# Uniform 64-row steps, and the top MLP of each finished chunk spread as pieces over later steps

A Trainium2 kernel in raw Bass, reviewed for correctness before it was run.

## The reference

~~~python
import numpy as np
import jax
import jax.numpy as jnp
def _softmax(x, axis=-1):
    return jax.nn.softmax(x, axis=axis)
def _gelu(x):
    return jax.nn.gelu(x, approximate=True)
def _silu(x):
    return jax.nn.silu(x)
def _sigmoid(x):
    return jax.nn.sigmoid(x)
def _layernorm(x, axis=-1, eps=1e-05):
    m = jnp.mean(x, axis=axis, keepdims=True)
    v = jnp.var(x, axis=axis, keepdims=True)
    return (x - m) / jnp.sqrt(v + eps)
def _scatter_add(tgt, idx, src, axis=0):
    return tgt.at[idx].add(src)
def _segment_sum(src, seg, n):
    return jax.ops.segment_sum(src, seg, n)
kernel_name = 'mk_dlrm_tower_d1_rec_r8_dcca1a'
def setup_inputs(seed: int=0):
    np.random.seed(seed)
    _w = jnp.asarray
    def _rec_inputs():
        import jax
        import jax.numpy as jnp
        _tk = jax.random.key(seed)
        dense_ctx = jax.random.normal(jax.random.fold_in(_tk, 190), (1024, 16), jnp.float32)
        ids = jnp.stack([jax.random.randint(jax.random.fold_in(_tk, 200 + f), (1024,), 0, v, jnp.int32) for f, v in enumerate([12500, 1250, 12500, 125000, 12500, 1250, 1250, 1000, 1000, 1250, 12500, 12500, 125000, 125000, 1250, 12500, 12500, 125000, 1250, 1000, 1000, 125000, 125000, 125000, 125000, 1000, 12500, 125000, 12500, 1250, 125000, 1000])], axis=1)
        tbl_0 = 0.05 * jax.random.normal(jax.random.fold_in(_tk, 500 + 0), (12500, 16), jnp.float32)
        tbl_1 = 0.05 * jax.random.normal(jax.random.fold_in(_tk, 500 + 1), (1250, 16), jnp.float32)
        tbl_2 = 0.05 * jax.random.normal(jax.random.fold_in(_tk, 500 + 2), (12500, 16), jnp.float32)
        tbl_3 = 0.05 * jax.random.normal(jax.random.fold_in(_tk, 500 + 3), (125000, 16), jnp.float32)
        tbl_4 = 0.05 * jax.random.normal(jax.random.fold_in(_tk, 500 + 4), (12500, 16), jnp.float32)
        tbl_5 = 0.05 * jax.random.normal(jax.random.fold_in(_tk, 500 + 5), (1250, 16), jnp.float32)
        tbl_6 = 0.05 * jax.random.normal(jax.random.fold_in(_tk, 500 + 6), (1250, 16), jnp.float32)
        tbl_7 = 0.05 * jax.random.normal(jax.random.fold_in(_tk, 500 + 7), (1000, 16), jnp.float32)
        tbl_8 = 0.05 * jax.random.normal(jax.random.fold_in(_tk, 500 + 8), (1000, 16), jnp.float32)
        tbl_9 = 0.05 * jax.random.normal(jax.random.fold_in(_tk, 500 + 9), (1250, 16), jnp.float32)
        tbl_10 = 0.05 * jax.random.normal(jax.random.fold_in(_tk, 500 + 10), (12500, 16), jnp.float32)
        tbl_11 = 0.05 * jax.random.normal(jax.random.fold_in(_tk, 500 + 11), (12500, 16), jnp.float32)
        tbl_12 = 0.05 * jax.random.normal(jax.random.fold_in(_tk, 500 + 12), (125000, 16), jnp.float32)
        tbl_13 = 0.05 * jax.random.normal(jax.random.fold_in(_tk, 500 + 13), (125000, 16), jnp.float32)
        tbl_14 = 0.05 * jax.random.normal(jax.random.fold_in(_tk, 500 + 14), (1250, 16), jnp.float32)
        tbl_15 = 0.05 * jax.random.normal(jax.random.fold_in(_tk, 500 + 15), (12500, 16), jnp.float32)
        tbl_16 = 0.05 * jax.random.normal(jax.random.fold_in(_tk, 500 + 16), (12500, 16), jnp.float32)
        tbl_17 = 0.05 * jax.random.normal(jax.random.fold_in(_tk, 500 + 17), (125000, 16), jnp.float32)
        tbl_18 = 0.05 * jax.random.normal(jax.random.fold_in(_tk, 500 + 18), (1250, 16), jnp.float32)
        tbl_19 = 0.05 * jax.random.normal(jax.random.fold_in(_tk, 500 + 19), (1000, 16), jnp.float32)
        tbl_20 = 0.05 * jax.random.normal(jax.random.fold_in(_tk, 500 + 20), (1000, 16), jnp.float32)
        tbl_21 = 0.05 * jax.random.normal(jax.random.fold_in(_tk, 500 + 21), (125000, 16), jnp.float32)
        tbl_22 = 0.05 * jax.random.normal(jax.random.fold_in(_tk, 500 + 22), (125000, 16), jnp.float32)
        tbl_23 = 0.05 * jax.random.normal(jax.random.fold_in(_tk, 500 + 23), (125000, 16), jnp.float32)
        tbl_24 = 0.05 * jax.random.normal(jax.random.fold_in(_tk, 500 + 24), (125000, 16), jnp.float32)
        tbl_25 = 0.05 * jax.random.normal(jax.random.fold_in(_tk, 500 + 25), (1000, 16), jnp.float32)
        tbl_26 = 0.05 * jax.random.normal(jax.random.fold_in(_tk, 500 + 26), (12500, 16), jnp.float32)
        tbl_27 = 0.05 * jax.random.normal(jax.random.fold_in(_tk, 500 + 27), (125000, 16), jnp.float32)
        tbl_28 = 0.05 * jax.random.normal(jax.random.fold_in(_tk, 500 + 28), (12500, 16), jnp.float32)
        tbl_29 = 0.05 * jax.random.normal(jax.random.fold_in(_tk, 500 + 29), (1250, 16), jnp.float32)
        tbl_30 = 0.05 * jax.random.normal(jax.random.fold_in(_tk, 500 + 30), (125000, 16), jnp.float32)
        tbl_31 = 0.05 * jax.random.normal(jax.random.fold_in(_tk, 500 + 31), (1000, 16), jnp.float32)
        _rk = jax.random.fold_in(_tk, 7)
        W_top1 = 0.0693375 * jax.random.normal(jax.random.fold_in(_tk, 801), (208, 512), jnp.float32)
        W_top2 = 0.0441942 * jax.random.normal(jax.random.fold_in(_tk, 802), (512, 256), jnp.float32)
        W_top3 = 0.0625 * jax.random.normal(jax.random.fold_in(_tk, 803), (256, 1), jnp.float32)
        b_top1 = jnp.zeros((512,), jnp.float32)
        b_top2 = jnp.zeros((256,), jnp.float32)
        return (dense_ctx, ids, tbl_0, tbl_1, tbl_2, tbl_3, tbl_4, tbl_5, tbl_6, tbl_7, tbl_8, tbl_9, tbl_10, tbl_11, tbl_12, tbl_13, tbl_14, tbl_15, tbl_16, tbl_17, tbl_18, tbl_19, tbl_20, tbl_21, tbl_22, tbl_23, tbl_24, tbl_25, tbl_26, tbl_27, tbl_28, tbl_29, tbl_30, tbl_31, W_top1, b_top1, W_top2, b_top2, W_top3)
    dense_ctx, ids, tbl_0, tbl_1, tbl_2, tbl_3, tbl_4, tbl_5, tbl_6, tbl_7, tbl_8, tbl_9, tbl_10, tbl_11, tbl_12, tbl_13, tbl_14, tbl_15, tbl_16, tbl_17, tbl_18, tbl_19, tbl_20, tbl_21, tbl_22, tbl_23, tbl_24, tbl_25, tbl_26, tbl_27, tbl_28, tbl_29, tbl_30, tbl_31, W_top1, b_top1, W_top2, b_top2, W_top3 = _rec_inputs()
    def _L0_rec_setup():
        import jax, jax.numpy as jnp
        import numpy as np
        B, M, D = (2048, 32, 16)
        LAYERS = [64, 64, 64]
        key = jax.random.key(seed)
        ks = jax.random.split(key, 4)
        inp = {'embeddings': jax.random.normal(ks[0], (B, M, D), dtype=jnp.float32)}
        hk_1 = M
        for i, hk in enumerate(LAYERS):
            scale = (2.0 / (M * hk_1 + hk)) ** 0.5
            inp[f'W{i}'] = jax.random.normal(ks[i + 1], (M, hk_1, hk), dtype=jnp.float32) * scale
            hk_1 = hk
        return inp
    _L0_rec_all = _L0_rec_setup()
    _L0_rec_in = {k: v for k, v in _L0_rec_all.items() if k in ('W0', 'W1', 'W2')}
    del _L0_rec_all
    return {'dense_ctx': dense_ctx, 'ids': ids, 'tbl_0': tbl_0, 'tbl_1': tbl_1, 'tbl_2': tbl_2, 'tbl_3': tbl_3, 'tbl_4': tbl_4, 'tbl_5': tbl_5, 'tbl_6': tbl_6, 'tbl_7': tbl_7, 'tbl_8': tbl_8, 'tbl_9': tbl_9, 'tbl_10': tbl_10, 'tbl_11': tbl_11, 'tbl_12': tbl_12, 'tbl_13': tbl_13, 'tbl_14': tbl_14, 'tbl_15': tbl_15, 'tbl_16': tbl_16, 'tbl_17': tbl_17, 'tbl_18': tbl_18, 'tbl_19': tbl_19, 'tbl_20': tbl_20, 'tbl_21': tbl_21, 'tbl_22': tbl_22, 'tbl_23': tbl_23, 'tbl_24': tbl_24, 'tbl_25': tbl_25, 'tbl_26': tbl_26, 'tbl_27': tbl_27, 'tbl_28': tbl_28, 'tbl_29': tbl_29, 'tbl_30': tbl_30, 'tbl_31': tbl_31, 'W_top1': W_top1, 'b_top1': b_top1, 'W_top2': W_top2, 'b_top2': b_top2, 'W_top3': W_top3, 'L0_rec_W0': _L0_rec_in['W0'], 'L0_rec_W1': _L0_rec_in['W1'], 'L0_rec_W2': _L0_rec_in['W2']}
def reference(dense_ctx, ids, tbl_0, tbl_1, tbl_2, tbl_3, tbl_4, tbl_5, tbl_6, tbl_7, tbl_8, tbl_9, tbl_10, tbl_11, tbl_12, tbl_13, tbl_14, tbl_15, tbl_16, tbl_17, tbl_18, tbl_19, tbl_20, tbl_21, tbl_22, tbl_23, tbl_24, tbl_25, tbl_26, tbl_27, tbl_28, tbl_29, tbl_30, tbl_31, W_top1, b_top1, W_top2, b_top2, W_top3, L0_rec_W0, L0_rec_W1, L0_rec_W2):
    import jax
    import jax.numpy as jnp
    def _L0_rec_ref(embeddings, W0, W1, W2):
        import jax, jax.numpy as jnp
        import numpy as np
        B, M, D = (2048, 32, 16)
        LAYERS = [64, 64, 64]
        x0 = embeddings
        xk = x0
        outs = []
        for W in (W0, W1, W2):
            xk = jax.nn.relu(jnp.einsum('bmd,bhd,mhk->bkd', x0, xk, W))
            outs.append(jnp.sum(xk, axis=2))
        return jnp.concatenate(outs, axis=1)
    e = jnp.stack([tbl_0[ids[:, 0]], tbl_1[ids[:, 1]], tbl_2[ids[:, 2]], tbl_3[ids[:, 3]], tbl_4[ids[:, 4]], tbl_5[ids[:, 5]], tbl_6[ids[:, 6]], tbl_7[ids[:, 7]], tbl_8[ids[:, 8]], tbl_9[ids[:, 9]], tbl_10[ids[:, 10]], tbl_11[ids[:, 11]], tbl_12[ids[:, 12]], tbl_13[ids[:, 13]], tbl_14[ids[:, 14]], tbl_15[ids[:, 15]], tbl_16[ids[:, 16]], tbl_17[ids[:, 17]], tbl_18[ids[:, 18]], tbl_19[ids[:, 19]], tbl_20[ids[:, 20]], tbl_21[ids[:, 21]], tbl_22[ids[:, 22]], tbl_23[ids[:, 23]], tbl_24[ids[:, 24]], tbl_25[ids[:, 25]], tbl_26[ids[:, 26]], tbl_27[ids[:, 27]], tbl_28[ids[:, 28]], tbl_29[ids[:, 29]], tbl_30[ids[:, 30]], tbl_31[ids[:, 31]]], axis=1)
    z = _L0_rec_ref(e, L0_rec_W0, L0_rec_W1, L0_rec_W2)
    z = z.reshape(z.shape[0], -1)
    h = jnp.concatenate([z, dense_ctx], axis=1)
    h = jnp.maximum(h @ W_top1 + b_top1, 0.0)
    h = jnp.maximum(h @ W_top2 + b_top2, 0.0)
    y = h @ W_top3
    return y
_drawn_inputs = setup_inputs
def setup_inputs(seed=0):
    import zlib
    import numpy as np
    out = dict(_drawn_inputs(seed))
    spreads = {'b_top1': (0.0, 2.0), 'b_top2': (0.0, 0.8)}
    factors = {'tbl_0': 8.0,
     'tbl_1': 8.0,
     'tbl_2': 8.0,
     'tbl_3': 8.0,
     'tbl_4': 8.0,
     'tbl_5': 8.0,
     'tbl_6': 8.0,
     'tbl_7': 8.0,
     'tbl_8': 8.0,
     'tbl_9': 8.0,
     'tbl_10': 8.0,
     'tbl_11': 8.0,
     'tbl_12': 8.0,
     'tbl_13': 8.0,
     'tbl_14': 8.0,
     'tbl_15': 8.0,
     'tbl_16': 8.0,
     'tbl_17': 8.0,
     'tbl_18': 8.0,
     'tbl_19': 8.0,
     'tbl_20': 8.0,
     'tbl_21': 8.0,
     'tbl_22': 8.0,
     'tbl_23': 8.0,
     'tbl_24': 8.0,
     'tbl_25': 8.0,
     'tbl_26': 8.0,
     'tbl_27': 8.0,
     'tbl_28': 8.0,
     'tbl_29': 8.0,
     'tbl_30': 8.0,
     'tbl_31': 8.0,
     'L0_rec_W0': 3.626,
     'L0_rec_W1': 8.0,
     'L0_rec_W2': 8.0,
     'dense_ctx': 7.609}
    for name, (base, spread) in spreads.items():
        noise = np.random.default_rng([zlib.crc32(name.encode()), seed]).standard_normal(out[name].shape)
        drawn = base * np.exp(spread * noise) if base else spread * noise
        out[name] = jnp.asarray(drawn.astype(out[name].dtype))
    for name, factor in factors.items():
        out[name] = (out[name] * factor).astype(out[name].dtype)
    return out
~~~

## The kernel before

This version passed the check below.

~~~python
from contextlib import ExitStack
import concourse.bass as bass
from concourse import mybir
F32 = mybir.dt.float32
I32 = mybir.dt.int32
ALU = mybir.AluOpType
ACT = mybir.ActivationFunctionType
AX_X = mybir.AxisListType.X
P = 128
BATCH = 1024
FIELDS = 32
DIM = 16
MAPS = 64
DENSE = 16
HID1, HID2 = 512, 256
ROWS = [12500, 1250, 12500, 125000, 12500, 1250, 1250, 1000, 1000, 1250, 12500, 12500, 125000, 125000, 1250,
        12500, 12500, 125000, 1250, 1000, 1000, 125000, 125000, 125000, 125000, 1000, 12500, 125000, 12500,
        1250, 125000, 1000]
COLS = BATCH * DIM
HALF = 512
PAIR = 2 * HALF
ROWS_OF = [32, 32] + [64] * 15
STEPS = len(ROWS_OF)
FIRST_ROW = [sum(ROWS_OF[:s]) for s in range(STEPS + 1)]
QUART = P // FIELDS
GATHERS_OF = [n // QUART for n in ROWS_OF]
GATHERS = max(GATHERS_OF)
TILES = FIELDS * MAPS // P
SHIFT = [13, 14, 15, 16] + list(range(1, 13))
LOW = 4
GROUP = 2
X0_ROWS = FIELDS + max(SHIFT)
SLOTS = 24
RING = 4
POOL_RING = 4
POOL_OF = {0: (0, 0), STEPS - 2: (5, 4), STEPS - 1: (5, 4)}
POOL_COUNT = [POOL_OF.get(s, (3, 3)) for s in range(STEPS)]
POOL_BEFORE = {0: [], 3: [2, 3, 5], 4: [2, 3, 4, 5], 5: [2, 3, 4, 5, 5]}
GATHERS_AFTER = {1: [1, 1, 8], 2: [1, 1, 4]}
def columns(s):
    return slice(DIM * FIRST_ROW[s], DIM * FIRST_ROW[s + 1])
def width(s):
    return DIM * ROWS_OF[s]
def half(s):
    return width(s) // 2
def pool_tiles(s, l):
    return list(range(TILES - POOL_COUNT[s][l - 1], TILES)) if l else []
def groups_of(s, l):
    tiles = list(range(TILES - POOL_COUNT[s][l - 1])) if l else list(range(LOW))
    return [tiles[i:i + GROUP] for i in range(0, len(tiles), GROUP)]
STAGES = [(0, 0)] + [x for s in range(STEPS) for x in ((s, 1), (s + 1, 0), (s, 2)) if x[0] < STEPS]
NUMBER = {x: n for n, x in enumerate(STAGES)}
def before(x):
    return sum(len(groups_of(*y)) for y in STAGES[:NUMBER[x]])
def after(x):
    return before(x) + len(groups_of(*x))
def pool_before(x):
    return sum(len(pool_tiles(*y)) for y in STAGES[:NUMBER[x]])
def pool_after(x):
    return pool_before(x) + len(pool_tiles(*x))
LAST = STEPS - 1
CHUNKS = [(0, 5), (5, 9), (9, 13), (13, 16), (16, 17)]
FINAL = len(CHUNKS) - 1
TURN = {end: c for c, (_, end) in enumerate(CHUNKS[:FINAL])}
CHUNK_ROWS = [FIRST_ROW[end] - FIRST_ROW[a] for a, end in CHUNKS]
CHUNK_B = max(CHUNK_ROWS)
def runs(c):
    a, end = CHUNKS[c]
    cuts = [a] + [s for s in range(a + 1, end) if ROWS_OF[s] != ROWS_OF[s - 1]] + [end]
    return list(zip(cuts, cuts[1:]))
def inputs_after(c):
    return sum(2 * 3 * len(runs(i)) for i in range(c + 1)) - (2 if c == FINAL else 0)
H1_TILES, H2_TILES = HID1 // P, HID2 // P
BANKS_OF_CHUNK = 4
PIECES_OF_CHUNK = H1_TILES + H2_TILES + 1
def summed2_after(s):
    return FIRST_ROW[min(s + 1, LAST)] // 2 + (1 if s == LAST else 0)
def slot(s, j):
    return (TILES * s + j) % SLOTS
def cin_tower_kernel(nc, table, ids, id_offset, dense_t, w0_a, w0_b, w0_sq, w1, w2,
                     wt1_a, wt1_b, bt1, wt2, bt2, wt3, x0_rows, out):
    with ExitStack() as ctx:
        def sb(name, shape, dt=F32):
            return ctx.enter_context(nc.sbuf_tensor(name, shape, dt))
        def psum(name, shape):
            return ctx.enter_context(nc.psum_tensor(name, shape, F32))
        def sem(name):
            return ctx.enter_context(nc.semaphore(name))
        ids_sb = sb("ids_sb", [P, BATCH // QUART], I32)
        off_sb = sb("off_sb", [P, 1], I32)
        row_sb = sb("row_sb", [P, BATCH // QUART], I32)
        emb = sb("emb", [P, 2, GATHERS * DIM])
        w0s_sb = sb("w0s_sb", [P, LOW, MAPS])
        wsq_sb = sb("wsq_sb", [P, MAPS])
        w1_sb = sb("w1_sb", [P, TILES, MAPS])
        w2_sb = sb("w2_sb", [P, TILES, MAPS])
        x0g = sb("x0g", [P, PAIR])
        x0bc = sb("x0bc", [P, SLOTS, PAIR])
        prod = sb("prod", [P, RING, GROUP, PAIR])
        squares = sb("squares", [P, PAIR])
        pool_prod = sb("pool_prod", [P, POOL_RING, PAIR])
        x1_sb = sb("x1_sb", [P, PAIR])
        x2_sb = sb("x2_sb", [P, PAIR])
        relu = sb("relu", [P, 3, HALF])
        z = sb("z", [P, 3, BATCH // 2])
        zt_a = sb("zt_a", [P, CHUNK_B])
        zt_b = sb("zt_b", [MAPS + DENSE, BATCH])
        wt1a_sb = sb("wt1a_sb", [P, HID1])
        wt1b_sb = sb("wt1b_sb", [MAPS + DENSE, HID1])
        wt2_sb = sb("wt2_sb", [P, H1_TILES, HID2])
        h1 = sb("h1", [P, H1_TILES, CHUNK_B])
        h2 = sb("h2", [P, H2_TILES, CHUNK_B])
        y_sb = sb("y_sb", [1, CHUNK_B])
        wt3_sb = sb("wt3_sb", [P, HID2 // P])
        bt1_sb = sb("bt1_sb", [P, HID1 // P])
        bt2_sb = sb("bt2_sb", [P, HID2 // P])
        w0a_in = pool_prod[:, 0, 0:LOW * MAPS].rearrange("p (t k) -> p t k", k=MAPS)
        w0b_in = pool_prod[:, 1, 0:LOW * MAPS].rearrange("p (t k) -> p t k", k=MAPS)
        wsq_in = pool_prod[:, 2, 0:MAPS]
        y_ps = [psum(f"y{i}_ps", [P, HALF]) for i in range(2)]
        x1_ps = psum("x1_ps", [P, 2, HALF])
        x2_ps = psum("x2_ps", [P, 2, HALF])
        x0g_ps = psum("x0g_ps", [P, 2, HALF])
        final_ps = [x0g_ps[:, 0, :], x0g_ps[:, 1, :], x1_ps[:, 0, :], x1_ps[:, 1, :]]
        ids_in = sem("ids_in")
        weights_in = sem("weights_in")
        mlp_in = sem("mlp_in")
        rows_done = sem("rows_done")
        gathered = [sem(f"gathered{i}") for i in range(2)]
        scratch_out = [sem(f"scratch_out{i}") for i in range(2)]
        x0g_in = sem("x0g_in")
        bc_in = [sem(f"bc_in{g}") for g in range(TILES // GROUP)]
        w0_ready = sem("w0_ready")
        x0g_placed = sem("x0g_placed")
        squared = sem("squared")
        squares_used = sem("squares_used")
        products = sem("products")
        products_used = sem("products_used")
        pool_products = sem("pool_products")
        pool_products_used = sem("pool_products_used")
        spread_done = [sem(f"spread{l}_done") for l in range(2)]
        copied = [sem(f"copied{l}") for l in range(2)]
        relu_done = [sem(f"relu{l}_done") for l in range(3)]
        summed = [sem(f"summed{l}") for l in range(3)]
        zt_ready = sem("zt_ready")
        zt_last = sem("zt_last")
        mlp_mm = sem("mlp_mm")
        mlp_act = sem("mlp_act")
        stored = sem("stored")
        def y_bank(x):
            return y_ps[NUMBER[x] % 2]
        block = ctx.enter_context(nc.Block())
        @block.sync
        def _(sp):
            def store_rows(s):
                turn, cols = s % 2, columns(s)
                sp.wait_ge(gathered[turn], 16 * sum(GATHERS_OF[turn:s + 1:2]))
                for a, b in ((0, FIELDS), (FIELDS, X0_ROWS)):
                    sp.dma_start(x0_rows[a:b, cols].rearrange("f (q c) -> f q c", q=QUART),
                                 emb[0:QUART * (b - a), turn, 0:DIM * GATHERS_OF[s]]).then_inc(scratch_out[turn], 16)
            def load_x0g(s):
                if s > 0:
                    sp.wait_ge(x0g_placed, s)
                    sp.wait_ge(squared, s)
                rows = bass.AP(x0_rows.tensor, DIM * FIRST_ROW[s],
                               [[COLS, FIELDS], [QUART * COLS, QUART], [1, width(s)]])
                sp.dma_start(x0g[:, 0:width(s)], rows).then_inc(x0g_in, 16)
            def wait_free(k):
                s, j = divmod(k, TILES)
                if j in pool_tiles(s, 2):
                    sp.wait_ge(pool_products, pool_before((s, 2)) + pool_tiles(s, 2).index(j) + 1)
                else:
                    sp.wait_ge(products, before((s, 2)) + j // GROUP + 1)
            def load_tiles(s):
                for j in range(TILES):
                    k = TILES * s + j
                    if k >= SLOTS:
                        wait_free(k - SLOTS)
                    rows = x0_rows[SHIFT[j]:SHIFT[j] + FIELDS, columns(s)].unsqueeze(1).to_broadcast(
                        [FIELDS, QUART, width(s)])
                    sp.dma_start(x0bc[:, slot(s, j), 0:width(s)], rows).then_inc(bc_in[j // GROUP], 16)
            sp.dma_start(ids_sb[:], ids).then_inc(ids_in, 16)
            sp.dma_start(off_sb[:], id_offset).then_inc(ids_in, 16)
            for dst, src in ((w0a_in, w0_a), (w0b_in, w0_b), (wsq_in, w0_sq), (w1_sb[:], w1), (w2_sb[:], w2)):
                sp.dma_start(dst, src).then_inc(weights_in, 16)
            for s in range(STEPS):
                store_rows(s)
                sp.wait_ge(scratch_out[s % 2], 32 * (s // 2 + 1))
                load_x0g(s)
                load_tiles(s)
                if s == 1:
                    for dst, src in ((wt1a_sb[:], wt1_a), (wt1b_sb[:], wt1_b), (wt2_sb[:], wt2), (wt3_sb[:], wt3),
                                     (bt1_sb[:], bt1), (bt2_sb[:], bt2), (zt_b[MAPS:, :], dense_t)):
                        sp.dma_start(dst, src).then_inc(mlp_in, 16)
            sp.wait_ge(stored, 16 * len(CHUNKS))
        @block.gpsimd
        def _(pool):
            def gather(s, a, b):
                turn = s % 2
                if a == 0 and s >= 2:
                    pool.wait_ge(scratch_out[turn], 32 * (s // 2))
                for n in range(a, b):
                    at = FIRST_ROW[s] // QUART + n
                    pool.indirect_dma_start(emb[:, turn, DIM * n:DIM * (n + 1)], None, table,
                                            bass.IndirectOffsetOnAxis(row_sb[:, at:at + 1], 0)
                                            ).then_inc(gathered[turn], 16)
            def layer(s, l, x):
                if not pool_tiles(s, l):
                    return
                gathers = GATHERS_AFTER[l]
                done = 0 if l == 1 else sum(GATHERS_AFTER[1])
                pool.wait_ge(copied[l - 1], 4 * (s + 1))
                for k, j in enumerate(pool_tiles(s, l)):
                    pool.wait_ge(bc_in[j // GROUP], 32 * (s + 1))
                    n = pool_before((s, l)) + k
                    if n >= POOL_RING:
                        pool.wait_ge(pool_products_used, n - POOL_RING + 1)
                    pool.tensor_tensor(pool_prod[:, n % POOL_RING, 0:width(s)], x0bc[:, slot(s, j), 0:width(s)],
                                       x[:, 0:width(s)], ALU.mult).then_inc(pool_products, 1)
                    if s + 2 < STEPS:
                        gather(s + 2, done, done + gathers[k])
                        done += gathers[k]
            pool.wait_ge(ids_in, 32)
            for cols in (slice(0, GATHERS_OF[0]), slice(GATHERS_OF[0], BATCH // QUART)):
                pool.tensor_tensor(row_sb[:, cols], ids_sb[:, cols],
                                   off_sb[:].to_broadcast([P, cols.stop - cols.start]), ALU.add).then_inc(rows_done, 1)
            pool.wait_ge(rows_done, 1)
            gather(0, 0, GATHERS_OF[0])
            pool.wait_ge(rows_done, 2)
            gather(1, 0, GATHERS_OF[1])
            gather(2, 0, GATHERS_OF[2])
            pool.wait_ge(w0_ready, 2)
            for s in range(STEPS):
                layer(s, 1, x1_sb)
                layer(s, 2, x2_sb)
        @block.vector
        def _(dve):
            def product(s, n, group, x, h=None):
                if n >= RING and h != 1:
                    dve.wait_ge(products_used, n - RING + 1)
                at, count = slot(s, group[0]), len(group)
                halves = slice(0, 2) if h is None else slice(h, h + 1)
                out, left = (t.rearrange("p t (h c) -> p t h c", h=2)[:, :, halves, :]
                             for t in (prod[:, n % RING, 0:count, 0:width(s)], x0bc[:, at:at + count, 0:width(s)]))
                right = x[:, halves, 0:half(s)].unsqueeze(1).to_broadcast(list(left.shape))
                made = dve.tensor_tensor(out, left, right, ALU.mult)
                if h != 0:
                    made.then_inc(products, 1)
            def layer0(s):
                dve.wait_ge(x0g_placed, s + 1)
                for g, group in enumerate(groups_of(s, 0)):
                    dve.wait_ge(bc_in[g], 32 * (s + 1))
                    product(s, before((s, 0)) + g, group, x0g_ps)
            def layer(s, l, x):
                for g, group in enumerate(groups_of(s, l)):
                    if l == 1:
                        dve.wait_ge(bc_in[g], 32 * (s + 1))
                    n = before((s, l)) + g
                    if g == 0:
                        for h in range(2):
                            dve.wait_ge(spread_done[l - 1], 4 * s + 2 * h + 2)
                            product(s, n, group, x, h)
                    else:
                        product(s, n, group, x)
            def sums(s, l):
                if l == 2:
                    dve.wait_ge(relu_done[2], summed2_after(LAST))
                else:
                    dve.wait_ge(relu_done[l], s + 1)
                dve.tensor_reduce(z[:, l, FIRST_ROW[s] // 2:FIRST_ROW[s + 1] // 2],
                                  relu[:, l, 0:half(s)].rearrange("p (b d) -> p b d", d=DIM), AX_X,
                                  ALU.add).then_inc(summed[l], 1)
            def last_input():
                dve.wait_ge(summed[2], 1)
                for h in range(2):
                    rows = ROWS_OF[LAST] // 2
                    at = FIRST_ROW[LAST] + rows * h
                    dve.tensor_copy(zt_b[0:MAPS, at:at + rows],
                                    z[MAPS * h:MAPS * (h + 1), 2, FIRST_ROW[LAST] // 2:]).then_inc(zt_last, 1)
            dve.wait_ge(weights_in, 16 * 5)
            dve.tensor_tensor(w0s_sb[:], w0a_in, w0b_in, ALU.add).then_inc(w0_ready, 1)
            dve.tensor_scalar(wsq_sb[:], wsq_in, 1.0 / QUART, None, ALU.mult).then_inc(w0_ready, 1)
            layer0(0)
            for s in range(STEPS):
                layer(s, 1, x1_ps)
                if s < LAST:
                    layer0(s + 1)
                sums(s, 0)
                layer(s, 2, x2_ps)
                sums(s, 1)
            sums(LAST, 2)
            last_input()
        @block.scalar
        def _(act):
            def place_x0g(s):
                act.wait_ge(x0g_in, 16 * (s + 1))
                if s > 0:
                    act.wait_ge(products, after((s - 1, 0)))
                act.activation(x0g_ps[:, :, 0:half(s)], x0g[:, 0:width(s)].rearrange("p (h c) -> p h c", h=2),
                               ACT.Copy).then_inc(x0g_placed, 1)
            def square(s):
                if s > 0:
                    act.wait_ge(squares_used, s)
                act.activation(squares[:, 0:width(s)], x0g[:, 0:width(s)], ACT.Square).then_inc(squared, 1)
            def finish(s, l, x=None, x_sb=None):
                ps = y_bank((s, l))
                act.wait_ge(products_used, after((s, l)))
                if x is not None:
                    for h in range(2):
                        for copy in range(2):
                            act.activation(x[MAPS * copy:MAPS * (copy + 1), h, 0:half(s)],
                                           ps[MAPS * h:MAPS * (h + 1), 0:half(s)], ACT.Relu
                                           ).then_inc(spread_done[l], 1)
                if l == 2 and s < LAST:
                    for b in range(ROWS_OF[s] // 2):
                        cols, at = slice(DIM * b, DIM * (b + 1)), FIRST_ROW[s] // 2 + b
                        act.activation(relu[:, l, cols], ps[:, cols], ACT.Relu,
                                       accum_out=z[:, l, at:at + 1]).then_inc(relu_done[l], 1)
                    return
                if s > 0 and l < 2:
                    act.wait_ge(summed[l], s)
                act.activation(relu[:, l, 0:half(s)], ps[:, 0:half(s)], ACT.Relu).then_inc(relu_done[l], 1)
                if x is not None:
                    act.wait_ge(relu_done[l], s + 1)
                    for h in range(2):
                        for copy in range(2):
                            act.activation(x_sb[MAPS * copy:MAPS * (copy + 1), half(s) * h:half(s) * (h + 1)],
                                           relu[MAPS * h:MAPS * (h + 1), l, 0:half(s)], ACT.Copy
                                           ).then_inc(copied[l], 1)
            def mlp_input(c, layers):
                first = FIRST_ROW[CHUNKS[c][0]]
                for l in layers:
                    if l == 2:
                        act.wait_ge(relu_done[2], summed2_after(CHUNKS[c][1] - 1))
                    else:
                        act.wait_ge(summed[l], CHUNKS[c][1])
                    for a, end in runs(c):
                        rows = slice(FIRST_ROW[a], FIRST_ROW[end])
                        dst = zt_b[0:MAPS, rows] if l == 2 else (
                            zt_a[MAPS * l:MAPS * (l + 1), rows.start - first:rows.stop - first])
                        dst = dst.rearrange("p (s h b) -> p s h b", s=end - a, h=2)
                        for h in range(2):
                            src = z[MAPS * h:MAPS * (h + 1), l, rows.start // 2:rows.stop // 2]
                            act.activation(dst[:, :, h, :], src.rearrange("p (s b) -> p s b", s=end - a),
                                           ACT.Copy).then_inc(zt_ready, 1)
            def hidden1(c):
                n = CHUNK_ROWS[c]
                for j in range(H1_TILES):
                    act.wait_ge(mlp_mm, BANKS_OF_CHUNK * c + (j + 1 if c == FINAL else j // 2 + 1))
                    ps = final_ps[j][:, 0:n] if c == FINAL else x0g_ps[:, j // 2, CHUNK_B * (j % 2):][:, 0:n]
                    act.activation(h1[:, j, 0:n], ps, ACT.Relu, bias=bt1_sb[:, j:j + 1]).then_inc(mlp_act, 1)
            def hidden2(c):
                n = CHUNK_ROWS[c]
                for j in range(H2_TILES):
                    act.wait_ge(mlp_mm, BANKS_OF_CHUNK * c + (H1_TILES + j + 1 if c == FINAL else 3))
                    ps = final_ps[j][:, 0:n] if c == FINAL else x0g_ps[:, 0, CHUNK_B * j:][:, 0:n]
                    act.activation(h2[:, j, 0:n], ps, ACT.Relu, bias=bt2_sb[:, j:j + 1]).then_inc(mlp_act, 1)
            def output(c):
                n, first = CHUNK_ROWS[c], FIRST_ROW[CHUNKS[c][0]]
                act.wait_ge(mlp_mm, BANKS_OF_CHUNK * c + (H1_TILES + H2_TILES + 1 if c == FINAL else 4))
                if c > 0:
                    act.wait_ge(stored, 16 * c)
                ps = final_ps[2] if c == FINAL else x0g_ps[:, 1, :]
                act.activation(y_sb[:, 0:n], ps[0:1, 0:n], ACT.Copy).then_inc(mlp_act, 1)
                act.wait_ge(mlp_act, PIECES_OF_CHUNK * (c + 1))
                act.dma_start(out[first:first + n, :].rearrange("b o -> o b"),
                              y_sb[:, 0:n]).then_inc(stored, 16)
            place_x0g(0)
            square(0)
            finish(0, 0, x1_ps, x1_sb)
            for s in range(STEPS):
                if s - 1 in TURN:
                    hidden2(TURN[s - 1])
                    output(TURN[s - 1])
                if s in TURN:
                    mlp_input(TURN[s], range(3))
                if s < LAST:
                    place_x0g(s + 1)
                    square(s + 1)
                finish(s, 1, x2_ps, x2_sb)
                if s < LAST:
                    finish(s + 1, 0, x1_ps, x1_sb)
                if s in TURN:
                    hidden1(TURN[s])
                if s == LAST:
                    hidden2(TURN[s])
                    output(TURN[s])
                    mlp_input(FINAL, range(2))
                finish(s, 2)
            hidden1(FINAL)
            hidden2(FINAL)
            output(FINAL)
        @block.tensor
        def _(pe):
            def contract(s, ps, w, moving, first, final):
                for h in range(2):
                    made = pe.matmul(ps[MAPS * h:MAPS * (h + 1), 0:half(s)], w,
                                     moving[:, half(s) * h:half(s) * (h + 1)], start=first, stop=final)
                return made
            def wait_bank(x):
                n = NUMBER[x]
                if n >= 2:
                    s, l = STAGES[n - 2]
                    pe.wait_ge(relu_done[l], summed2_after(s) if l == 2 else s + 1)
            def layer0(s):
                wait_bank((s, 0))
                ps = y_bank((s, 0))
                pe.wait_ge(squared, s + 1)
                contract(s, ps, wsq_sb[:], squares[:], True, False).then_inc(squares_used, 1)
                groups = groups_of(s, 0)
                for g, group in enumerate(groups):
                    n = before((s, 0)) + g
                    pe.wait_ge(products, n + 1)
                    for i, t in enumerate(group):
                        made = contract(s, ps, w0s_sb[:, t, :], prod[:, n % RING, i, :], False, t == LOW - 1)
                    made.then_inc(products_used, 1)
            def layer(s, l, w, between={}):
                wait_bank((s, l))
                ps = y_bank((s, l))
                groups, tiles = groups_of(s, l), pool_tiles(s, l)
                for g, group in enumerate(groups):
                    if g in between:
                        between[g]()
                    for k, t in enumerate(tiles):
                        if POOL_BEFORE[len(tiles)][k] == g:
                            n = pool_before((s, l)) + k
                            pe.wait_ge(pool_products, n + 1)
                            contract(s, ps, w[:, t, :], pool_prod[:, n % POOL_RING, :], False,
                                     False).then_inc(pool_products_used, 1)
                    n = before((s, l)) + g
                    pe.wait_ge(products, n + 1)
                    last = g == len(groups) - 1
                    for i, t in enumerate(group):
                        made = contract(s, ps, w[:, t, :], prod[:, n % RING, i, :], g == i == 0,
                                        last and i == len(group) - 1)
                    made.then_inc(products_used, 1)
            def hidden1(c):
                n, first = CHUNK_ROWS[c], FIRST_ROW[CHUNKS[c][0]]
                b = slice(first, first + n)
                pe.wait_ge(zt_ready, inputs_after(c))
                for j in range(H1_TILES):
                    ps, out_f = x0g_ps[:, j // 2, CHUNK_B * (j % 2):][:, 0:n], slice(P * j, P * (j + 1))
                    pe.matmul(ps, wt1a_sb[:, out_f], zt_a[:, 0:n], start=True, stop=False)
                    made = pe.matmul(ps, wt1b_sb[:, out_f], zt_b[:, b], start=False, stop=True)
                    if j % 2 == 1:
                        made.then_inc(mlp_mm, 1)
            def hidden2(c):
                n = CHUNK_ROWS[c]
                pe.wait_ge(mlp_act, PIECES_OF_CHUNK * c + H1_TILES)
                for j in range(H2_TILES):
                    for k in range(H1_TILES):
                        made = pe.matmul(x0g_ps[:, 0, CHUNK_B * j:][:, 0:n], wt2_sb[:, k, P * j:P * (j + 1)],
                                         h1[:, k, 0:n], start=k == 0, stop=k == H1_TILES - 1)
                made.then_inc(mlp_mm, 1)
            def output(c):
                n = CHUNK_ROWS[c]
                pe.wait_ge(mlp_act, PIECES_OF_CHUNK * c + H1_TILES + H2_TILES)
                for k in range(H2_TILES):
                    made = pe.matmul(x0g_ps[0:1, 1, 0:n], wt3_sb[:, k:k + 1], h2[:, k, 0:n], start=k == 0,
                                     stop=k == H2_TILES - 1)
                made.then_inc(mlp_mm, 1)
            def last_chunk():
                n, b = ROWS_OF[LAST], slice(FIRST_ROW[LAST], BATCH)
                pe.wait_ge(zt_ready, inputs_after(FINAL))
                pe.wait_ge(mlp_act, PIECES_OF_CHUNK * FINAL)
                for j in range(H1_TILES):
                    pe.matmul(final_ps[j][:, 0:n], wt1a_sb[:, P * j:P * (j + 1)], zt_a[:, 0:n], start=True, stop=False)
                pe.wait_ge(zt_last, 2)
                for j in range(H1_TILES):
                    pe.matmul(final_ps[j][:, 0:n], wt1b_sb[:, P * j:P * (j + 1)], zt_b[:, b], start=False,
                              stop=True).then_inc(mlp_mm, 1)
                pe.wait_ge(mlp_act, PIECES_OF_CHUNK * FINAL + H1_TILES)
                for j in range(H2_TILES):
                    for k in range(H1_TILES):
                        made = pe.matmul(final_ps[j][:, 0:n], wt2_sb[:, k, P * j:P * (j + 1)], h1[:, k, 0:n],
                                         start=k == 0, stop=k == H1_TILES - 1)
                    made.then_inc(mlp_mm, 1)
                pe.wait_ge(mlp_act, PIECES_OF_CHUNK * FINAL + H1_TILES + H2_TILES)
                for k in range(H2_TILES):
                    made = pe.matmul(final_ps[2][0:1, 0:n], wt3_sb[:, k:k + 1], h2[:, k, 0:n], start=k == 0,
                                     stop=k == H2_TILES - 1)
                made.then_inc(mlp_mm, 1)
            pe.wait_ge(weights_in, 16 * 5)
            pe.wait_ge(w0_ready, 2)
            layer0(0)
            for s in range(STEPS):
                layer(s, 1, w1_sb, {1: lambda: output(TURN[s - 1])} if s - 1 in TURN else {})
                if s < LAST:
                    layer0(s + 1)
                if s in TURN:
                    pe.wait_ge(mlp_in, 16 * 7)
                    hidden1(TURN[s])
                if s == LAST:
                    layer(s, 2, w2_sb, {2: lambda: hidden2(TURN[s]), 4: lambda: output(TURN[s])})
                else:
                    layer(s, 2, w2_sb)
                    if s in TURN:
                        hidden2(TURN[s])
            last_chunk()
def kernel(**inputs):
    import numpy as np
    import concourse.bacc as bacc
    from concourse.bass_utils import run_bass_kernel_spmd
    get = {k: np.asarray(v) for k, v in inputs.items()}
    w0 = get["L0_rec_W0"]
    p = np.arange(P)[:, None]
    left = (p // QUART + np.array(SHIFT)[None, :]) % FIELDS
    maps = np.broadcast_to(p % MAPS, left.shape)
    right = np.broadcast_to((p // QUART + QUART * (p % QUART)) % FIELDS, left.shape)
    low, other = left[:, :LOW], right[:, :LOW]
    twice = (low - other) % FIELDS == FIELDS // 2
    offsets = np.concatenate([[0], np.cumsum(ROWS)[:-1]]).astype(np.int32)
    arrays = {
        "table": np.concatenate([get[f"tbl_{f}"] for f in range(FIELDS)], axis=0),
        "ids": np.concatenate([get["ids"].T[:, FIRST_ROW[s]:FIRST_ROW[s + 1]].reshape(P, -1) for s in range(STEPS)],
                              axis=1),
        "id_offset": np.repeat(offsets, QUART)[:, None],
        "dense_t": get["dense_ctx"].T,
        "w0_a": w0[low, other],
        "w0_b": np.where(twice[:, :, None], np.zeros_like(w0[0, 0]), w0[other, low]),
        "w0_sq": w0[right[:, 0], right[:, 0]],
        "w1": get["L0_rec_W1"][left, maps],
        "w2": get["L0_rec_W2"][left, maps],
        "wt1_a": get["W_top1"][0:P],
        "wt1_b": get["W_top1"][P:],
        "bt1": get["b_top1"].reshape(HID1 // P, P).T,
        "wt2": get["W_top2"].reshape(HID1 // P, P, HID2).transpose(1, 0, 2),
        "bt2": get["b_top2"].reshape(HID2 // P, P).T,
        "wt3": get["W_top3"].reshape(HID2 // P, P).T,
    }
    arrays = {k: np.ascontiguousarray(a) for k, a in arrays.items()}
    nc = bacc.Bacc("TRN2", target_bir_lowering=False, num_devices=1)
    args = [nc.dram_tensor(k, a.shape, mybir.dt.from_np(a.dtype), kind="ExternalInput").ap()
            for k, a in arrays.items()]
    x0_rows = nc.dram_tensor("x0_rows", [X0_ROWS, COLS], F32, kind="Internal").ap()
    out = nc.dram_tensor("out", [BATCH, 1], F32, kind="ExternalOutput").ap()
    cin_tower_kernel(nc, *args, x0_rows, out)
    r = run_bass_kernel_spmd(nc, [arrays], core_ids=[0])
    return r.results[0]["out"]
~~~

## The change

The batch is cut into sixteen equal steps of 64 rows, in place of two 32-row steps and fifteen 64-row ones, so GpSimd takes its share of products from step 0 and all gathers for step s+2 ride in step s. The dense tower of a finished chunk is split into five pieces: two halves of the first layer, two halves of the second, and the output. `PIECES` assigns these to successive steps, so that TensorE and ScalarE take a small MLP load per step. Each piece borrows the `x0g_ps` banks between the last layer-0 read of one step and the placement of the next x0.

~~~diff
--- before.py
+++ after.py
@@ -18,9 +18,9 @@
         1250, 125000, 1000]
 COLS = BATCH * DIM
 HALF = 512
 PAIR = 2 * HALF
-ROWS_OF = [32, 32] + [64] * 15
+ROWS_OF = [64] * 16
 STEPS = len(ROWS_OF)
 FIRST_ROW = [sum(ROWS_OF[:s]) for s in range(STEPS + 1)]
 QUART = P // FIELDS
 GATHERS_OF = [n // QUART for n in ROWS_OF]
@@ -32,9 +32,9 @@
 X0_ROWS = FIELDS + max(SHIFT)
 SLOTS = 24
 RING = 4
 POOL_RING = 4
-POOL_OF = {0: (0, 0), STEPS - 2: (5, 4), STEPS - 1: (5, 4)}
+POOL_OF = {STEPS - 2: (5, 4), STEPS - 1: (5, 4)}
 POOL_COUNT = [POOL_OF.get(s, (3, 3)) for s in range(STEPS)]
 POOL_BEFORE = {0: [], 3: [2, 3, 5], 4: [2, 3, 4, 5], 5: [2, 3, 4, 5, 5]}
 GATHERS_AFTER = {1: [1, 1, 8], 2: [1, 1, 4]}
 def columns(s):
@@ -58,11 +58,15 @@
     return sum(len(pool_tiles(*y)) for y in STAGES[:NUMBER[x]])
 def pool_after(x):
     return pool_before(x) + len(pool_tiles(*x))
 LAST = STEPS - 1
-CHUNKS = [(0, 5), (5, 9), (9, 13), (13, 16), (16, 17)]
+CHUNKS = [(0, 4), (4, 8), (8, 12), (12, 15), (15, 16)]
 FINAL = len(CHUNKS) - 1
-TURN = {end: c for c, (_, end) in enumerate(CHUNKS[:FINAL])}
+FIRST_A, FIRST_B, SECOND_A, SECOND_B, THIRD = range(5)
+PIECES = {}
+for c, (_, end) in enumerate(CHUNKS[:FINAL]):
+    for piece in (FIRST_A, FIRST_B, SECOND_A, SECOND_B, THIRD):
+        PIECES.setdefault(end + min(piece, CHUNKS[c + 1][1] - end - 1), []).append((c, piece))
 CHUNK_ROWS = [FIRST_ROW[end] - FIRST_ROW[a] for a, end in CHUNKS]
 CHUNK_B = max(CHUNK_ROWS)
 def runs(c):
     a, end = CHUNKS[c]
@@ -70,10 +74,12 @@
     return list(zip(cuts, cuts[1:]))
 def inputs_after(c):
     return sum(2 * 3 * len(runs(i)) for i in range(c + 1)) - (2 if c == FINAL else 0)
 H1_TILES, H2_TILES = HID1 // P, HID2 // P
-BANKS_OF_CHUNK = 4
+SIGNALS_OF_CHUNK = 5
 PIECES_OF_CHUNK = H1_TILES + H2_TILES + 1
+def taken_before(s):
+    return sum(2 if piece in (FIRST_A, FIRST_B) else 1 for i in range(s) for _, piece in PIECES.get(i, []))
 def summed2_after(s):
     return FIRST_ROW[min(s + 1, LAST)] // 2 + (1 if s == LAST else 0)
 def slot(s, j):
     return (TILES * s + j) % SLOTS
@@ -227,9 +233,8 @@
             pool.wait_ge(rows_done, 1)
             gather(0, 0, GATHERS_OF[0])
             pool.wait_ge(rows_done, 2)
             gather(1, 0, GATHERS_OF[1])
-            gather(2, 0, GATHERS_OF[2])
             pool.wait_ge(w0_ready, 2)
             for s in range(STEPS):
                 layer(s, 1, x1_sb)
                 layer(s, 2, x2_sb)
@@ -295,8 +300,11 @@
             def place_x0g(s):
                 act.wait_ge(x0g_in, 16 * (s + 1))
                 if s > 0:
                     act.wait_ge(products, after((s - 1, 0)))
+                taken = taken_before(s - 1)
+                if taken > 0:
+                    act.wait_ge(mlp_act, taken)
                 act.activation(x0g_ps[:, :, 0:half(s)], x0g[:, 0:width(s)].rearrange("p (h c) -> p h c", h=2),
                                ACT.Copy).then_inc(x0g_placed, 1)
             def square(s):
                 if s > 0:
@@ -342,55 +350,58 @@
                         for h in range(2):
                             src = z[MAPS * h:MAPS * (h + 1), l, rows.start // 2:rows.stop // 2]
                             act.activation(dst[:, :, h, :], src.rearrange("p (s b) -> p s b", s=end - a),
                                            ACT.Copy).then_inc(zt_ready, 1)
-            def hidden1(c):
-                n = CHUNK_ROWS[c]
-                for j in range(H1_TILES):
-                    act.wait_ge(mlp_mm, BANKS_OF_CHUNK * c + (j + 1 if c == FINAL else j // 2 + 1))
-                    ps = final_ps[j][:, 0:n] if c == FINAL else x0g_ps[:, j // 2, CHUNK_B * (j % 2):][:, 0:n]
-                    act.activation(h1[:, j, 0:n], ps, ACT.Relu, bias=bt1_sb[:, j:j + 1]).then_inc(mlp_act, 1)
-            def hidden2(c):
-                n = CHUNK_ROWS[c]
-                for j in range(H2_TILES):
-                    act.wait_ge(mlp_mm, BANKS_OF_CHUNK * c + (H1_TILES + j + 1 if c == FINAL else 3))
-                    ps = final_ps[j][:, 0:n] if c == FINAL else x0g_ps[:, 0, CHUNK_B * j:][:, 0:n]
-                    act.activation(h2[:, j, 0:n], ps, ACT.Relu, bias=bt2_sb[:, j:j + 1]).then_inc(mlp_act, 1)
-            def output(c):
+            def hidden1(c, j, signal, ps):
+                act.wait_ge(mlp_mm, SIGNALS_OF_CHUNK * c + signal)
+                act.activation(h1[:, j, 0:CHUNK_ROWS[c]], ps, ACT.Relu, bias=bt1_sb[:, j:j + 1]).then_inc(mlp_act, 1)
+            def hidden2(c, j, signal, ps):
+                act.wait_ge(mlp_mm, SIGNALS_OF_CHUNK * c + signal)
+                act.activation(h2[:, j, 0:CHUNK_ROWS[c]], ps, ACT.Relu, bias=bt2_sb[:, j:j + 1]).then_inc(mlp_act, 1)
+            def output(c, signal, ps):
                 n, first = CHUNK_ROWS[c], FIRST_ROW[CHUNKS[c][0]]
-                act.wait_ge(mlp_mm, BANKS_OF_CHUNK * c + (H1_TILES + H2_TILES + 1 if c == FINAL else 4))
+                act.wait_ge(mlp_mm, SIGNALS_OF_CHUNK * c + signal)
                 if c > 0:
                     act.wait_ge(stored, 16 * c)
-                ps = final_ps[2] if c == FINAL else x0g_ps[:, 1, :]
-                act.activation(y_sb[:, 0:n], ps[0:1, 0:n], ACT.Copy).then_inc(mlp_act, 1)
+                act.activation(y_sb[:, 0:n], ps, ACT.Copy).then_inc(mlp_act, 1)
                 act.wait_ge(mlp_act, PIECES_OF_CHUNK * (c + 1))
-                act.dma_start(out[first:first + n, :].rearrange("b o -> o b"),
-                              y_sb[:, 0:n]).then_inc(stored, 16)
+                act.dma_start(out[first:first + n, :].rearrange("b o -> o b"), y_sb[:, 0:n]).then_inc(stored, 16)
+            def take(c, piece):
+                n = CHUNK_ROWS[c]
+                if piece in (FIRST_A, FIRST_B):
+                    for j in range(2):
+                        hidden1(c, 2 * piece + j, piece + 1, x0g_ps[:, piece, CHUNK_B * j:CHUNK_B * j + n])
+                elif piece in (SECOND_A, SECOND_B):
+                    j = piece - SECOND_A
+                    hidden2(c, j, piece + 1, x0g_ps[:, j, 0:n])
+                else:
+                    output(c, piece + 1, x0g_ps[0:1, 1, 0:n])
+            def last_chunk():
+                n = CHUNK_ROWS[FINAL]
+                for j in range(H1_TILES):
+                    hidden1(FINAL, j, j + 1, final_ps[j][:, 0:n])
+                for j in range(H2_TILES):
+                    hidden2(FINAL, j, H1_TILES + j + 1, final_ps[j][:, 0:n])
+                output(FINAL, H1_TILES + H2_TILES + 1, final_ps[2][0:1, 0:n])
             place_x0g(0)
             square(0)
             finish(0, 0, x1_ps, x1_sb)
             for s in range(STEPS):
-                if s - 1 in TURN:
-                    hidden2(TURN[s - 1])
-                    output(TURN[s - 1])
-                if s in TURN:
-                    mlp_input(TURN[s], range(3))
+                for c, piece in PIECES.get(s, []):
+                    if piece == FIRST_A:
+                        mlp_input(c, range(3))
                 if s < LAST:
                     place_x0g(s + 1)
                     square(s + 1)
                 finish(s, 1, x2_ps, x2_sb)
                 if s < LAST:
                     finish(s + 1, 0, x1_ps, x1_sb)
-                if s in TURN:
-                    hidden1(TURN[s])
+                for c, piece in PIECES.get(s, []):
+                    take(c, piece)
                 if s == LAST:
-                    hidden2(TURN[s])
-                    output(TURN[s])
                     mlp_input(FINAL, range(2))
                 finish(s, 2)
-            hidden1(FINAL)
-            hidden2(FINAL)
-            output(FINAL)
+            last_chunk()
         @block.tensor
         def _(pe):
             def contract(s, ps, w, moving, first, final):
                 for h in range(2):
@@ -418,10 +429,10 @@
                 wait_bank((s, l))
                 ps = y_bank((s, l))
                 groups, tiles = groups_of(s, l), pool_tiles(s, l)
                 for g, group in enumerate(groups):
-                    if g in between:
-                        between[g]()
+                    for c, piece in between.get(g, []):
+                        mlp(c, piece)
                     for k, t in enumerate(tiles):
                         if POOL_BEFORE[len(tiles)][k] == g:
                             n = pool_before((s, l)) + k
                             pe.wait_ge(pool_products, n + 1)
@@ -433,32 +444,31 @@
                     for i, t in enumerate(group):
                         made = contract(s, ps, w[:, t, :], prod[:, n % RING, i, :], g == i == 0,
                                         last and i == len(group) - 1)
                     made.then_inc(products_used, 1)
-            def hidden1(c):
+            def mlp(c, piece):
                 n, first = CHUNK_ROWS[c], FIRST_ROW[CHUNKS[c][0]]
-                b = slice(first, first + n)
-                pe.wait_ge(zt_ready, inputs_after(c))
-                for j in range(H1_TILES):
-                    ps, out_f = x0g_ps[:, j // 2, CHUNK_B * (j % 2):][:, 0:n], slice(P * j, P * (j + 1))
-                    pe.matmul(ps, wt1a_sb[:, out_f], zt_a[:, 0:n], start=True, stop=False)
-                    made = pe.matmul(ps, wt1b_sb[:, out_f], zt_b[:, b], start=False, stop=True)
-                    if j % 2 == 1:
-                        made.then_inc(mlp_mm, 1)
-            def hidden2(c):
-                n = CHUNK_ROWS[c]
-                pe.wait_ge(mlp_act, PIECES_OF_CHUNK * c + H1_TILES)
-                for j in range(H2_TILES):
+                if piece in (FIRST_A, FIRST_B):
+                    if piece == FIRST_A:
+                        pe.wait_ge(zt_ready, inputs_after(c))
+                        if c > 0:
+                            pe.wait_ge(mlp_act, PIECES_OF_CHUNK * c)
+                    for j in range(2):
+                        ps = x0g_ps[:, piece, CHUNK_B * j:CHUNK_B * j + n]
+                        out_f = slice(P * (2 * piece + j), P * (2 * piece + j + 1))
+                        pe.matmul(ps, wt1a_sb[:, out_f], zt_a[:, 0:n], start=True, stop=False)
+                        made = pe.matmul(ps, wt1b_sb[:, out_f], zt_b[:, first:first + n], start=False, stop=True)
+                elif piece in (SECOND_A, SECOND_B):
+                    j = piece - SECOND_A
+                    pe.wait_ge(mlp_act, PIECES_OF_CHUNK * c + H1_TILES)
                     for k in range(H1_TILES):
-                        made = pe.matmul(x0g_ps[:, 0, CHUNK_B * j:][:, 0:n], wt2_sb[:, k, P * j:P * (j + 1)],
+                        made = pe.matmul(x0g_ps[:, j, 0:n], wt2_sb[:, k, P * j:P * (j + 1)],
                                          h1[:, k, 0:n], start=k == 0, stop=k == H1_TILES - 1)
-                made.then_inc(mlp_mm, 1)
-            def output(c):
-                n = CHUNK_ROWS[c]
-                pe.wait_ge(mlp_act, PIECES_OF_CHUNK * c + H1_TILES + H2_TILES)
-                for k in range(H2_TILES):
-                    made = pe.matmul(x0g_ps[0:1, 1, 0:n], wt3_sb[:, k:k + 1], h2[:, k, 0:n], start=k == 0,
-                                     stop=k == H2_TILES - 1)
+                else:
+                    pe.wait_ge(mlp_act, PIECES_OF_CHUNK * c + H1_TILES + H2_TILES)
+                    for k in range(H2_TILES):
+                        made = pe.matmul(x0g_ps[0:1, 1, 0:n], wt3_sb[:, k:k + 1], h2[:, k, 0:n], start=k == 0,
+                                         stop=k == H2_TILES - 1)
                 made.then_inc(mlp_mm, 1)
             def last_chunk():
                 n, b = ROWS_OF[LAST], slice(FIRST_ROW[LAST], BATCH)
                 pe.wait_ge(zt_ready, inputs_after(FINAL))
@@ -483,20 +493,22 @@
             pe.wait_ge(weights_in, 16 * 5)
             pe.wait_ge(w0_ready, 2)
             layer0(0)
             for s in range(STEPS):
-                layer(s, 1, w1_sb, {1: lambda: output(TURN[s - 1])} if s - 1 in TURN else {})
+                layer(s, 1, w1_sb)
                 if s < LAST:
                     layer0(s + 1)
-                if s in TURN:
-                    pe.wait_ge(mlp_in, 16 * 7)
-                    hidden1(TURN[s])
-                if s == LAST:
-                    layer(s, 2, w2_sb, {2: lambda: hidden2(TURN[s]), 4: lambda: output(TURN[s])})
-                else:
-                    layer(s, 2, w2_sb)
-                    if s in TURN:
-                        hidden2(TURN[s])
+                between = {}
+                for c, piece in PIECES.get(s, []):
+                    if c == piece == 0:
+                        pe.wait_ge(mlp_in, 16 * 7)
+                    if piece == THIRD:
+                        between.setdefault(4, []).append((c, piece))
+                    elif piece in (SECOND_A, SECOND_B) and (c, FIRST_B) in PIECES[s]:
+                        between.setdefault(2, []).append((c, piece))
+                    else:
+                        mlp(c, piece)
+                layer(s, 2, w2_sb, between)
             last_chunk()
 def kernel(**inputs):
     import numpy as np
     import concourse.bacc as bacc
~~~

## The check

The check is the build for the chip, then a run in the instruction-level simulator with its race detector on. The run must end, and the outputs must be finite and agree with the reference within bounds. The ways it can end:

A. it passes
B. a data race: two accesses to the same memory (SBUF, PSUM or DRAM) that nothing orders, a PSUM bank conflict among them
C. a semaphore race: a wait that different increments can meet, or an increment or clear that is not ordered with a wait and can change what the wait sees
D. deadlock or hang: instructions wait on each other for ever, whether the build finds the cycle, the simulator stops, or the run times out
E. NaN or inf turns up in an output or on the way
F. wrong values: finite, but they differ from the reference by more than the check allows
G. a read of memory that was never written or still holds another tile's data, or an access out of bounds
H. the build refuses the kernel: no space, an operand or instruction that the hardware rules do not allow, or a check of the builder such as low-precision accumulation
I. the chip stops the program with an error

## The review, before the run

**Schedule.** `PIECES` puts chunk 0 on steps 4, 5, 6, 7, 7 and chunk 1 on 8, 9, 10, 11, 11. Chunk 2 is on 12, 13, 14, 14, 14, and chunk 3 has all five pieces on 15. Chunk sizes are 256, 256, 256, 192 and 64, so `CHUNK_B` stays 256 and no buffer grows.

**`x0g_ps`, the place that deserves the least trust.** ScalarE writes it in `place_x0g`, VectorE reads it in layer 0, and TensorE and ScalarE use it for the MLP.
- A piece in step s is issued after `layer0(s + 1)` (at step 15, after `layer0(15)`), whose `pe.wait_ge(products, n + 1)` covers both VectorE groups that read the banks. `FIRST_B` has no wait of its own and rests on this.
- In iteration s, ScalarE calls `place_x0g(s + 1)`, which waits for `taken_before(s)`. That counts every piece of steps below s, all already issued on ScalarE. The wait can be met, and each read was preceded by an `mlp_mm` wait.
- At step 15, `FIRST_A` uses bank 0 and `FIRST_B` bank 1. The second-layer pieces wait for `mlp_act` 25, when all four h1 reads are done. `THIRD` waits for 27 before overwriting bank 1. `last_chunk` waits for 28 before reusing the banks.

**Counts.** TensorE gives one `mlp_mm` per piece, five per chunk, and ScalarE waits for `5c + piece + 1`. `mlp_act` gets 2+2+1+1+1 = 7, which is `PIECES_OF_CHUNK`. In the final chunk the signals are 20+1 to 20+7 on both sides. `zt_ready` gets 6 per chunk and 4 at the end, 28 in all, which equals `inputs_after(FINAL)`. `relu_done[2]` is 480 after step 14 and 481 at the end, as `summed2_after` says. `stored` ends at 80.

**Deadlock.** TensorE and ScalarE take pieces in the same order. At step 7, ScalarE blocks on `THIRD`, which TensorE issues before group 4 of layer 2. Groups 0 to 3 need `relu_done[1]`, `spread_done[1]` and `copied[1]`, all signalled by `finish(7, 1)` before the takes. Step 14 has the same form. At step 15 the second-layer pieces sit at group 2 and the output at group 4 of six groups, so every `between` key is reached.

**MLP buffers.** `zt_a` is rewritten only after ScalarE has passed the `FIRST_B` signal of the previous chunk. `h1` and `h2` are rewritten after the signals of `SECOND_B` and `THIRD`. `y_sb` is guarded by `stored`. `mlp_in` is awaited on TensorE at chunk 0's first piece, and ScalarE's bias reads inherit that through `mlp_mm`.

**Step 0 on GpSimd.** This is new. `pool_prod` slots 0 to 2 first hold `w0a_in`, `w0b_in` and `wsq_in`, and `pool.wait_ge(w0_ready, 2)` comes before any product. With tiles 13 to 15 on GpSimd, VectorE has seven groups, and `POOL_BEFORE[3]` = 2, 3, 5 lies inside them. `pool_before((0, 2))` is 3, which matches `wait_free`.

**Gathers.** `GATHERS_AFTER` sums to 10 + 6 = 16, one full step. It is indexed only for s up to 13, where the tile counts are (3, 3). `gather(2, ...)` still waits for `scratch_out[0]` 32 before overwriting `emb`. SP needs those rows only at step 2, and the GpSimd products that precede the gathers need only step 0 tiles, so there is no cycle.

**`x0bc` slots.** Tile 11 moves from GpSimd to VectorE between layers in steps 14 and 15, but only tiles 0 to 7 of step 14 are reused. In layer 2, VectorE has no `bc_in` wait, and `bc_in[5]` from layer 1 covers tile 11. The first eight tiles of step 1 load without a free wait, as in the passing version.

**Layout and numerics.** Ids, gathers, z columns and the (s, h, b) shuffle all follow `ROWS_OF`. Each bank group opens with `start=True`, and the second h1 tile of a bank opens only after the first is complete. The arithmetic is unchanged.

A 91%, B 3%, C 2%, D 2%, E 0.2%, F 0.8%, G 0.5%, H 0.4%, I 0.1%.

Forecast: A

## The result

The version passed the check. It also gave the right result on a Trainium2 chip.

## An earlier try

An earlier version of this change deadlocked:

~~~text
DeadlockException: Deadlock detected!
simulate(): machine quiescent with 43 timeline(s) still parked — deadlock:
  core 0 I-2607: parked on SemWait { wait: SyncWait { sync_type: semaphore, id: 122, ant_name: Some("products_used"), wait_mode: sem_ge_imm, wait_value: Some(247), wait_reg: None }, receive_overhead_ns: 7 }
  core 0 I-2609: parked on DeviceAcquire { device: Engine { engine: DVE, component: WAIT_STAGE }, role: OTHER, parts: DeviceParts { mask: 65535, mode: 0 } }
  core 0 I-2611: parked on DeviceAcquire { device: Engine { engine: DVE, component: WAIT_STAGE }, role: OTHER, parts: DeviceParts { mask: 65535, mode: 0 } }
  core 0 I-2613: parked on DeviceAcquire { device: Engine { engine: DVE, component: WAIT_STAGE }, role: OTHER, parts: DeviceParts { mask: 65535, mode: 0 } }
  core 0 I-2615: parked on DeviceAcquire { device: Engine { engine: DVE, component: WAIT_STAGE }, role: OTHER, parts: DeviceParts { mask: 65535, mode: 0 } }
  core 0 I-2616: parked on DeviceAcquire { device: Engine { engine: DVE, component: WAIT_STAGE }, role: OTHER, parts: DeviceParts { mask: 65535, mode: 0 } }
[cut]
~~~

From that version to this one:

~~~diff
--- before.py
+++ after.py
@@ -65,7 +65,7 @@
 PIECES = {}
 for c, (_, end) in enumerate(CHUNKS[:FINAL]):
     for piece in (FIRST_A, FIRST_B, SECOND_A, SECOND_B, THIRD):
-        PIECES.setdefault(min(end + min(piece, SECOND_B), LAST), []).append((c, piece))
+        PIECES.setdefault(end + min(piece, CHUNKS[c + 1][1] - end - 1), []).append((c, piece))
 CHUNK_ROWS = [FIRST_ROW[end] - FIRST_ROW[a] for a, end in CHUNKS]
 CHUNK_B = max(CHUNK_ROWS)
 def runs(c):
~~~

## Which parts matter

Each of these was run through the same check:

- the change without its part at lines 231 to 299 (from `gather(2, 0, GATHERS_OF[2])`) of the kernel before: failed with a data race ("RaceCondition: Single-core race (core 0) / WRITE(emb) without proper synchronization with prior op WRITE(emb) that updates gathered0 to 272, but this WRITE only waited on gathered0 >= 256. Both are SDMA packets (numbered per (queue, engine) ring, over the whole run, in the order their producers registered them): prior is packets on SWDGE queue 0 (qPoolDynamic) engines 0,1,2,3,4,5,6,7,8,9,10,11,12,13,14,15 (#32 on engine 0); current is packets on SWDGE queue 0 (qPoolDynamic) engines 0,1,2,3,4,5,6,7,8,9,10,11,12,13,14,15 (#48 on engine 0): same ring (engin")

## Why

**Pieces stay inside their window.** `PIECES.setdefault(end + min(piece, CHUNKS[c + 1][1] - end - 1), [])` places chunk c's pieces in steps `end` to `CHUNKS[c + 1][1] - 1`. Chunk 2 lands on 12, 13, 14, 14, 14 and chunk 3 entirely on 15. No step holds pieces of two chunks.

The earlier try shows why this matters; only that line differs. There chunk 2 had `SECOND_B` and `THIRD` at step 15, beside all of chunk 3. In TensorE's code order at step 15:
1. `mlp(2, SECOND_B)` is issued at once.
2. `(2, THIRD)` is deferred to group 4 of `layer(15, 2)`.
3. `mlp(3, FIRST_A)` is issued at once and waits at `pe.wait_ge(mlp_act, PIECES_OF_CHUNK * c)`, which is 21.
4. `layer(15, 2)` follows, with chunk 2's `THIRD` inside it.

The waiter is item 3 and what it needs lies behind it in item 4. `mlp_act` stands at 14 + 4 + 2 = 20 at best. The 21st increment is ScalarE's `output(2, ...)`, which waits for `mlp_mm` 15, and TensorE gives that only in item 4.

The tool text fits this count. There are 252 groups and `layer(15, 2)` starts at n = 246. VectorE's wait for `products_used` 247 is the one for n = 250, group 4 of that layer. It needs TensorE to have used n = 246, the first group of item 4.

In the passing version, chunk 2's `THIRD` runs inside `layer(14, 2)`, so 21 is reached without any TensorE work from step 15.

**Step 2's gathers are issued once.** `POOL_OF` no longer has `0: (0, 0)`, so step 0 now runs GpSimd tiles and calls `gather(s + 2, done, done + gathers[k])` for step 2. The line `gather(2, 0, GATHERS_OF[2])` therefore had to go.

The run without that part raced on `emb`. The first sixteen gathers bring `gathered0` to 256. The prior write reaching 272 is the first gather of step 2 in the prologue, packet #32 after two sets of sixteen. Packet #48 is the same gather again from step 0. The wait inside `gather` is `pool.wait_ge(scratch_out[turn], 32 * (s // 2))`, which covers step 0's rows through SP's wait for 256 but not the first copy of step 2's gathers.

**`x0g_ps` banks.** A piece in a step s before the last follows `layer0(s + 1)` on TensorE, whose `pe.wait_ge(products, n + 1)` covers VectorE's reads. Step 15 has no next layer 0, and the reads for `layer0(15)` were already waited for in step 14. The next `place_x0g` comes after ScalarE's takes and waits `act.wait_ge(mlp_act, taken)`. Placing step 9, for example, waits for `taken_before(8)` = 7, all of chunk 0. Moving the pieces ahead of `layer0(s + 1)` would let TensorE overwrite values that VectorE still multiplies (not run).

**Counts.** Each piece gives one `mlp_mm`, five for each chunk before the last, and ScalarE waits for `SIGNALS_OF_CHUNK * c + signal`. `mlp_act` gets 2 + 2 + 1 + 1 + 1 = 7, equal to `PIECES_OF_CHUNK`. Leaving `BANKS_OF_CHUNK = 4` as the stride would let a chunk's waits pass on the previous chunk's signals (not run).

**Not settled.** The part left out spans lines 231 to 299, which takes in both the gather removal and the new `mlp_act` wait in `place_x0g`. The reported race is the one on `emb`, so no run shows whether that wait is needed by itself. No timing is shown, so the benefit of spreading the pieces is open too.

## On a chip

A simulator pass is by itself no proof for silicon, in a bank that three engines share as elsewhere; the Trainium skill ("PSUM — Partial Sum Buffer") states that the chip does not arbitrate a PSUM collision but raises an error, and that colliding reads mostly return wrong data. This version did give the right result on a Trainium2 chip, and the semaphore chain around `x0g_ps` in the code is a reason to expect that to repeat. How often or under what load it was run is not shown.

## The review in hindsight

The forecast was right. Two steps decided it: writing out the piece schedule per step ("Chunk 2 is on 12, 13, 14, 14, 14, and chunk 3 has all five pieces on 15"), and following ScalarE's block at step 7 to the place in TensorE's stream that frees it.

There is one real gap. The review says "TensorE and ScalarE take pieces in the same order" and places the deferred pieces of steps 7, 14 and 15, but it does not say what keeps that order when TensorE defers some pieces into `layer(s, 2, ...)` and issues others at once. Here the order holds because no step mixes two chunks. The wait that depends on this, `pe.wait_ge(mlp_act, PIECES_OF_CHUNK * c)` at `FIRST_A`, is never quoted. By the count above, it is where TensorE stopped in the earlier try. Setting chunk 3's 21 against the step of chunk 2's `THIRD` would have closed it by a line of code.

The gather section checks that step 0's share sums to a full step and that `emb` waits for `scratch_out`. It does not say that the removed prologue gather would have doubled those writes, which the run with that part left out shows.

## What to carry to other kernels

When work is cut into pieces and spread over loop trips, write out which pieces share a trip and in what order each engine issues them, including pieces deferred into a later call. Then check that each wait on an earlier group's last piece stands behind that piece in the waiter's own stream. When a prologue's work moves into the loop, remove it from the prologue in the same change: a repeated write to a buffer that nothing orders after the first is a race even when it carries the same data. In a deadlock report, turn the awaited value back into a loop position, since that shows whose increment is missing and at which loop position.
